# A change to a kernel

A Trainium2 kernel in raw Bass. Each change is traced through the code before it is run; then its result is given, and at the end why.

## The inputs

The reference program's inputs, by name, type and shape:

~~~text
x: float32 [64, 64, 128]
ctx_1024: float32 [64, 64, 128]
itok_BxS_8_8191: int32 [64, 64]
itok_BxS2_1_8191: int32 [64, 64]
mask_BxS2_if0: int32 [64, 64]
mask_BxSxS2_if1: int32 [64, 64, 64]
g_xattn: float32 [4]
g_ffn: float32 [4]
L0_xattn_Wq: float32 [128, 1024]
L0_xattn_bq: float32 [1024]
L0_xattn_Wk: float32 [128, 1024]
L0_xattn_bk: float32 [1024]
L0_xattn_Wv: float32 [128, 1024]
L0_xattn_bv: float32 [1024]
L0_xattn_Wu: float32 [1024, 128]
L0_xattn_bu: float32 [128]
L0_ffn_rw1: float32 [128, 512]
L0_ffn_rb1: float32 [512]
L0_ffn_rw2: float32 [512, 8]
L0_ffn_rb2: float32 [8]
L0_ffn_ew1: float32 [8, 128, 512]
L0_ffn_eb1: float32 [8, 512]
L0_ffn_ew2: float32 [8, 512, 128]
L0_ffn_eb2: float32 [8, 128]
L1_xattn_w_q: float32 [128, 128]
L1_xattn_b_q: float32 [128]
L1_xattn_w_k: float32 [128, 128]
L1_xattn_b_k: float32 [128]
L1_xattn_w_v: float32 [128, 128]
L1_xattn_b_v: float32 [128]
L1_xattn_w_o: float32 [128, 128]
L1_xattn_b_o: float32 [128]
L1_ffn_router_DE: float32 [128, 8]
L1_ffn_w1_eDF: float32 [8, 128, 352]
L1_ffn_w3_eDF: float32 [8, 128, 352]
L1_ffn_w2_eFD: float32 [8, 352, 128]
L1_ffn_ws1_DF: float32 [128, 352]
L1_ffn_ws3_DF: float32 [128, 352]
L1_ffn_ws2_FD: float32 [352, 128]
L2_xattn_Wk: float32 [128, 128]
L2_xattn_bk: float32 [128]
L2_xattn_Wv: float32 [128, 128]
L2_xattn_bv: float32 [128]
L2_xattn_Wq: float32 [128, 128]
L2_xattn_bq: float32 [128]
L2_xattn_Woff: float32 [80, 128]
L2_xattn_boff: float32 [80]
L2_xattn_Wo: float32 [128, 128]
L2_xattn_bo: float32 [128]
L2_ffn_gate_w: float32 [8, 128]
L2_ffn_we_gate: float32 [8, 128, 128]
L2_ffn_we_up: float32 [8, 128, 128]
L2_ffn_we_down: float32 [8, 128, 128]
L2_ffn_ws_gate: float32 [256, 128]
L2_ffn_ws_up: float32 [256, 128]
L2_ffn_ws_down: float32 [128, 256]
L3_xattn_W_q: float32 [128, 128]
L3_xattn_W_k: float32 [128, 128]
L3_xattn_W_v: float32 [128, 128]
L3_xattn_W_o: float32 [128, 128]
L3_ffn_gate_w: float32 [8, 128]
L3_ffn_gate_b: float32 [8]
L3_ffn_w1: float32 [8, 512, 128]
L3_ffn_b1: float32 [8, 512]
L3_ffn_w2: float32 [8, 128, 512]
L3_ffn_b2: float32 [8, 128]
~~~

## The kernel

This version passes the check below. Parts that the changes do not touch are left out, as marked.

~~~python
from contextlib import ExitStack
import numpy as np
import concourse.bass as bass
from concourse import mybir
ALU = mybir.AluOpType
ACT = mybir.ActivationFunctionType
AX = mybir.AxisListType
F32 = mybir.dt.float32
I32 = mybir.dt.int32
P = 128
B, S, D = 64, 64, 128
NT = B * S // P
# ... lines 13 to 15 left out
H = 16
HP = H // 2
# ... lines 18 to 33 left out
CONST, NCONST = layout(("ident", P), ("before", P), ("ones", P), ("iota8", E), ("iota64", S),
                       ("slopes", H), ("headmask", 4), ("refloc", H * NK))
ROWS, NROWS = layout(("bv0", 1024), ("bu0", D), ("bv1", D), ("bo1", D), ("bv2", D), ("boff", H * NK),
                     ("bo2", D), ("g", 8))
COLS, NCOLS = layout(("bq0", 8), ("bk0", 8), ("bq1", 1), ("bk1", 1), ("bq2", 1), ("bk2", 1), ("rb1", 4),
                     ("rb2", 1), ("eb1", E * 4), ("gb3", 1), ("b13", E * 4), ("eb2", D), ("b23", D))
WA0, NWA0 = layout(("q", 1024), ("k", 1024), ("v", 1024), ("u", 1024))
WSA, NWSA = layout(("q1", D), ("k1", D), ("v1", D), ("o1", D), ("q2", D), ("k2", D), ("v2", D),
                   ("off2", H * NK), ("o2", D), ("q3", D), ("k3", D), ("v3", D), ("o3", D))
WF0, NWF0 = layout(("rw1", 512), ("rw2", 4 * E), ("w1", E * 512), ("w2", E * 512))
WF1, NWF1 = layout(("router", E), ("w1", 9 * F1), ("w3", 9 * F1), ("w2", 9 * 3 * D))
WF2, NWF2 = layout(("router", E), ("w1", 10 * D), ("w3", 10 * D), ("w2", 10 * D))
# ... lines 46 to 64 left out
x_updated ln_stats_done ln_aggr_done ln_shifted ln_guessed newton_steps xn_centred xn_ready xn_turned xt_group_ready xt_tile_ready
ctx_staged q_projected k_projected v_projected q_ready k_ready v_ready kexp_ready scores_ready scores_copied
row_max_ready scores_centred exp_ready exp_sum_ready exp_recip_ready probs_ready probs_turned probs_t_ready
heads_summed heads_ready heads_scaled qs_ready ks_ready vs_projected cdup_staged vm_ready sum_plus_one heads_turned heads_t_ready out_projected x_biased
# ... lines 69 to 74 left out
route_steps mask_ready prefix_ready comb_ready xg_ready xg_turned xg_t_ready pe_passed dve_passed pool_passed""".split()
def flamingo(nc, x_in, ctx_t, wa0, wsa, wf0, wf1, wf2, wf3, rows_in, cols_in, consts_in, mask2, qpos, kpos, maskq,
             out, stop_after=8):
    with ExitStack() as stack:
        def sb(name, width, dt=F32):
            return stack.enter_context(nc.sbuf_tensor(name, [P, width], dt))
        sem = {n: stack.enter_context(nc.semaphore(n)) for n in SEMAPHORES}
        x_sb = sb("x_sb", NT * D)
        xt_sb = sb("xt_sb", NT * P)
        ctx_sb = sb("ctx_sb", NT * P)
        xn_sb = sb("xn_sb", NT * D)
# ... lines 86 to 92 left out
        gbias_sb = sb("gbias_sb", 3 * D)
# ... lines 94 to 105 left out
        xb_sb = sb("xb_sb", D)
        arena = sb("arena", 10700)
        ps = stack.enter_context(nc.psum_tensor("ps", [P, 4096], F32))
# ... lines 109 to 117 left out
        ident = const("ident")
        def bank(n, a=0, b=512):
# ... lines 120 to 136 left out
        vm = [cut(HP * 32) for _ in range(2)]
        ex = [cut(1024) for _ in range(2)]
        pt, ob, obt = cut(1024), cut(P), cut(P)
# ... lines 140 to 151 left out
        def need(eng, name, value):
            if not (isinstance(value, int) and value <= 0):
                eng.wait_ge(sem[name], value)
        def hold(eng, name):
            eng.sem_inc(sem[name], 1)
        def x_tiles(t, w):
            return x_sb[:, bass.ds(t * D, w * D)]
        def ln_dve(dve, n, t, w, first=False):
            if isinstance(n, int) and n < NG or first:
                need(dve, "x_loaded", 16)
            else:
                need(dve, "x_updated", n - NG + 1)
            need(dve, "xn_ready", n)
            hold(dve, "dve_passed")
            for u in range(w):
                i = dve.bn_stats(stats_sb[:, 6 * u:6 * u + 6], x_sb[:, bass.ds((t + u) * D, D)])
            i.then_inc(sem["ln_stats_done"], 1)
            need(dve, "ln_stats_done", n + 1)
            hold(dve, "dve_passed")
# ... lines 171 to 175 left out
            dve.tensor_scalar(newt_sb[:, 0:w], var, EPS, None, ALU.add).then_inc(sem["ln_shifted"], 1)
# ... lines 177 to 180 left out
            dve.tensor_scalar(rstd_sb[:, 0:w].bitcast(I32), shift_sb[:, 0:w], -1.0, float(0x5F3759DF),
                              ALU.mult, ALU.add).then_inc(sem["ln_guessed"], 1)
        def ln_pool(pool, n, t, w, keep=False):
            need(pool, "ln_guessed", n + 1)
            y, v, a = rstd_sb[:, 0:w], newt_sb[:, 0:w], shift_sb[:, 0:w].bitcast(F32)
            for k in range(3):
                pool.tensor_tensor(a, y, y, ALU.mult).then_inc(sem["newton_steps"], 1)
                need(pool, "newton_steps", 12 * n + 4 * k + 1)
                pool.tensor_tensor(a, a, v, ALU.mult).then_inc(sem["newton_steps"], 1)
                need(pool, "newton_steps", 12 * n + 4 * k + 2)
                hold(pool, "pool_passed")
                pool.tensor_scalar(a, a, -0.5, 1.5, ALU.mult, ALU.add).then_inc(sem["newton_steps"], 1)
                need(pool, "newton_steps", 12 * n + 4 * k + 3)
                pool.tensor_tensor(y, y, a, ALU.mult).then_inc(sem["newton_steps"], 1)
                need(pool, "newton_steps", 12 * n + 4 * k + 4)
            need(pool, "xn_turned", n)
            hold(pool, "pool_passed")
            def wide(a):
                return a.unsqueeze(2).broadcast_to([P, w, D])
            def rows_of(a):
                return a.rearrange("p (w d) -> p w d", d=D)
            mean = moments_sb[:, 0:2 * w].rearrange("p (w c) -> p w c", c=2)[:, :, 0]
            xns = rows_of(xns_sb[:, 0:w * D])
            pool.tensor_tensor(xns, rows_of(x_tiles(t, w)), wide(mean), ALU.subtract).then_inc(sem["xn_centred"], 1)
            need(pool, "xn_centred", n + 1)
            if keep:
                pool.tensor_tensor(rows_of(xn_sb[:, bass.ds(t * D, w * D)]), xns, wide(y), ALU.mult)
            pool.tensor_tensor(xns, xns, wide(y), ALU.mult).then_inc(sem["xn_ready"], 1)
        def updates(n):
            return n - NG + 1
        def ln_pe(pe, n, out_ps, w):
            need(pe, "xn_ready", n + 1)
            for u in range(w):
                i = pe.transpose(out_ps[:, u * P:(u + 1) * P], xns_sb[:, u * D:(u + 1) * D], ident)
            i.then_inc(sem["xn_turned"], 1)
        def ln_act(act, n, out_ps, t, w):
            need(act, "xn_turned", n + 1)
            act.activation(xt_sb[:, bass.ds(t * P, w * P)], out_ps[:, 0:w * P], ACT.Copy).then_inc(
                sem["xt_group_ready" if w == GT else "xt_tile_ready"], w)
        def ln_number_attn(layer, t):
# ... lines 221 to 229 stand in the diff
                u = i * 2 + first
                step(u, first % 2)
                step(u + 1, (first + 1) % 2)
            for u in range(last, NT + lag):
                step(u, u % 2)
        def on(u, back):
            return not isinstance(u, int) or 0 <= u - back < NT
        def a0_w(name):
            return view(slab1, WA0, name)
        Q0 = ps[:, 0:1024]
        K0 = ps[:, 1024:2048]
        T0 = ps[:, 2048:3072]
        S0 = ps[:, 3072:4096]
        def a0_pe(pe):
            need(pe, "wa0_loaded", 16)
            def step(u, p):
                cur, old = on(u, 0), on(u, 1)
                t = u - 1
                if cur:
# ... lines 249 to 251 left out
                    for c in range(8):
                        i = pe.matmul(Q0[:, c * P:(c + 1) * P], a0_w("q")[:, c * P:(c + 1) * P],
                                      xt_sb[:, bass.ds(u * P, P)], start=True, stop=True)
# ... lines 255 to 260 left out
                if old:
                    need(pe, "probs_ready", t + 1)
                    need(pe, "x_updated", updates(ln_number_attn(0, t - 1)))
                    need(pe, "xt_tile_ready", t - 1)
                    for c in range(8):
                        i = pe.transpose(T0[:, c * P:(c + 1) * P], e0[1 - p][:, c * P:(c + 1) * P], ident)
                    i.then_inc(sem["probs_turned"], 1)
                if cur:
# ... lines 269 to 275 left out
                    hold(pe, "pe_passed")
# ... lines 277 to 283 left out
                if old:
                    need(pe, "v_ready", t + 1)
                    need(pe, "probs_t_ready", t + 1)
                    hold(pe, "pe_passed")
# ... lines 288 to 295 left out
                if on(u, 2):
                    if old:
                        need(pe, "probs_t_ready", t + 1)
                    need(pe, "xt_tile_ready", u - 2)
                    ln_pe(pe, ln_number_attn(0, u - 2), T0[:, 512:640], 1)
# ... lines 301 to 306 left out
            steps(pe, 2, step)
        def a0_dve(dve):
            def evict(src, dst, bias, ready, full, t):
                need(dve, full, t + 1)
                dve.tensor_tensor(dst.rearrange("p (c t) -> p c t", c=8), src.rearrange("p (c t) -> p c t", c=8),
                                  bias, ALU.add).then_inc(sem[ready], 1)
            def step(u, p):
                t = u - 1
                if on(u, 1):
                    o = e0[1 - p].rearrange("p (h t) -> p h t", h=H)
                    need(dve, "exp_ready", t + 1)
                    need(dve, "probs_ready", t)
                    dve.tensor_reduce(rs_sb[:, H:2 * H], o, AX.X, ALU.add).then_inc(sem["exp_sum_ready"], 1)
                    need(dve, "exp_sum_ready", t + 1)
                    dve.reciprocal(rs_sb[:, 2 * H:3 * H], rs_sb[:, H:2 * H]).then_inc(sem["exp_recip_ready"], 1)
# ... lines 322 to 332 left out
                if on(u, 1):
                    n = ln_number_attn(0, t)
                    need(dve, "out_projected", t + 1)
                    need(dve, "x_biased", t + 1)
                    dve.scalar_tensor_tensor(x_tiles(t, 1), T0[:, 0:P], gain_sb[:, 0:1], xb_sb[:], ALU.mult,
                                             ALU.add).then_inc(sem["x_updated"], 1)
                    ln_dve(dve, n, t, 1)
            steps(dve, 2, step)
        def a0_act(act):
            def step(u, p):
                t = u - 1
                if on(u, 1):
                    need(act, "probs_turned", t + 1)
                    act.activation(pt0, T0, ACT.Copy).then_inc(sem["probs_t_ready"], 1)
                if on(u, 0):
                    need(act, "scores_centred", u + 1)
                    act.activation(e0[p], e0[p], ACT.Exp, scale=HD0 ** -0.5).then_inc(sem["exp_ready"], 1)
                if on(u, 1):
                    need(act, "heads_summed", t + 1)
                    act.activation(ot0.rearrange("p (c b q) -> p b c q", c=8, b=2),
                                   K0.rearrange("p (b c q) -> p b c q", b=2, c=8),
                                   ACT.Copy).then_inc(sem["heads_ready"], 1)
                if on(u, 2):
                    ln_act(act, ln_number_attn(0, u - 2), T0[:, 512:640], u - 2, 1)
            steps(act, 2, step)
        def a0_pool(pool):
            def stage(t, p):
                need(pool, "v_projected", t - 1)
                pool.tensor_copy(c0[p], ctx_sb[:, bass.ds(t * P, P)]).then_inc(sem["ctx_staged"], 1)
            def step(u, p):
                if isinstance(u, int) and u == 0:
                    stage(0, 0)
                if on(u, 1):
                    t, o = u - 1, e0[1 - p].rearrange("p (h t) -> p h t", h=H)
                    need(pool, "exp_recip_ready", t + 1)
# ... lines 368 to 371 left out
                if on(u, 1):
                    need(pool, "x_updated", updates(ln_number_attn(0, t - 1)))
                    hold(pool, "pool_passed")
                    pool.tensor_tensor(xb_sb[:], x_sb[:, bass.ds(t * D, D)], gbias_sb[:, 0:D],
                                       ALU.add).then_inc(sem["x_biased"], 1)
                    ln_pool(pool, ln_number_attn(0, t), t, 1)
            steps(pool, 2, step)
        USED_IN = dict(qs_ready=(1, 2, 3), ks_ready=(1, 2, 3), kexp_ready=(1, 2, 3), heads_scaled=(1, 2, 3),
                       heads_turned=(1, 2, 3), heads_t_ready=(1, 2, 3), biased_ready=(3,), bias_scaled=(3,),
                       vs_projected=(1, 3), cdup_staged=(1, 2, 3), vm_ready=(1, 2, 3), scores_centred=(0, 1, 3),
                       scores_ready=(0, 1, 2, 3), row_max_ready=(0, 1, 3), exp_ready=(0, 1, 3),
                       exp_sum_ready=(0, 1, 3), exp_recip_ready=(0, 1, 3), probs_turned=(0, 1, 2, 3),
                       probs_t_ready=(0, 1, 2, 3), heads_summed=(0, 1, 2, 3), out_projected=(0, 1, 2, 3),
                       x_biased=(0, 1, 2), sum_plus_one=(3,),
# ... lines 386 to 390 left out
        def tile_need(eng, layer, name, tiles):
            need(eng, name, tiles + NT * sum(l < layer for l in USED_IN[name]))
        XB = bank(0)
        SB = ps[:, 512:2560].rearrange("p (r x) -> p r x", r=4)[:, :, 0:256]
        PTB = ps[:, 2560:3584]
# ... lines 396 to 400 left out
        def narrow_project(pe, L, u, p):
            pe.matmul(XB[:, 0:P], w_attn(L, "q"), xt_sb[:, bass.ds(u * P, P)], start=True, stop=True)
            pe.matmul(XB[:, P:2 * P], w_attn(L, "k"), ctx_sb[:, bass.ds(u * P, P)], start=True, stop=True)
            for b in range(2):
                i = pe.matmul(XB[:, 256 + b * P:256 + (b + 1) * P], cdup[p][:, b * P:(b + 1) * P],
                              w_attn(L, "v"), start=True, stop=True)
            i.then_inc(sem["vs_projected"], 1)
        def narrow_scores(pe, p):
            for r in range(4):
                rows = slice(32 * r, 32 * r + 32)
                for b in range(2):
                    i = pe.matmul(SB[64 * b:64 * b + 64, r, :], qt[p][rows, 64 * b:64 * b + 64],
                                  kexp[p][rows, 256 * b:256 * b + 256], start=True, stop=True)
            i.then_inc(sem["scores_ready"], 1)
        def narrow_heads(pe, L, t, old_p):
            tile_need(pe, L, "vm_ready", t + 1)
            need(pe, "x_updated", updates(ln_number_attn(L, t - 1)))
            for c in range(HP):
# ... lines 419 to 427 stand in the diff
            tile_need(act, L, "vs_projected", u + 1)
            for dst, at, name, done in ((qt[p], 0, "bq", "qs_ready"), (kt[p], P, "bk", "ks_ready")):
                if L == 3:
                    i = act.activation(dst, XB[:, at:at + P], ACT.Copy)
                else:
                    i = act.activation(dst, XB[:, at:at + P], ACT.Identity, bias=col(f"{name}{L}"))
                i.then_inc(sem[done], 1)
        def narrow_values(dve, L, u, p):
            tile_need(dve, L, "ks_ready", u + 1)
            hold(dve, "dve_passed")
            for h2, r in enumerate(halves()):
                dst = vm[p][r].rearrange("p (c b h d) -> p h b c d", c=HP, b=2, h=2)[:, h2]
                src = XB[r, 256:512].rearrange("p (b c h d) -> p h b c d", b=2, c=HP, h=2)[:, h2]
                if L == 3:
                    i = dve.tensor_copy(dst, src)
                else:
                    bv = row(f"bv{L}")[r].rearrange("p (c h d) -> p h c d", c=HP, h=2)[:, h2]
                    i = dve.tensor_tensor(dst, src, bv.unsqueeze(1).broadcast_to([64, 2, HP, HD]), ALU.add)
            i.then_inc(sem["vm_ready"], 1)
        def narrow_scale(dve, L, t, recip):
            tile_need(dve, L, "heads_summed", t + 1)
            for b, r in enumerate(halves()):
                i = dve.tensor_tensor(ob[r].rearrange("p (c h d) -> p c h d", c=HP, h=2),
                                      OB[r, 0:256].rearrange("p (c b h d) -> p b c h d", c=HP, b=2, h=2)[:, b],
                                      recip[r].rearrange("p (c h) -> p c h", h=2).unsqueeze(3).broadcast_to(
                                          [64, HP, 2, HD]), ALU.mult)
            i.then_inc(sem["heads_scaled"], 1)
        def narrow_update(dve, L, t):
            tile_need(dve, L, "out_projected", t + 1)
            if L == 3:
                res = x_tiles(t, 1)
            else:
                tile_need(dve, L, "x_biased", t + 1)
                res = xb_sb[:]
            dve.scalar_tensor_tensor(x_tiles(t, 1), OB[:, 384:512], gain_sb[:, L:L + 1], res, ALU.mult,
                                     ALU.add).then_inc(sem["x_updated"], 1)
            ln_dve(dve, ln_number_attn(L, t), t, 1)
        def narrow_stage(pool, L, t, p):
            tile_need(pool, L, "vs_projected", t - 1)
            pool.tensor_copy(cdup[p].rearrange("p (b c t) -> p b c t", b=2, c=2),
                             ctx_sb[:, bass.ds(t * P, P)].rearrange("p (b t) -> p b t", b=2).unsqueeze(2).broadcast_to(
                                 [P, 2, 2, S])).then_inc(sem["cdup_staged"], 1)
        def narrow_expand(pool, L, u, p):
            tile_need(pool, L, "ks_ready", u + 1)
            pool.tensor_tensor(kexp[p].rearrange("p (b h t) -> p b h t", b=2, h=4),
# ... lines 473 to 485 stand in the diff
        def a13_pe(L):
# ... lines 487 to 505 stand in the diff
                        tile_need(pe, L, "biased_ready" if L == 3 else "scores_centred", u)
# ... lines 507 to 541 stand in the diff
                zero_values(dve)
# ... lines 543 to 548 stand in the diff
                                          ALU.add).then_inc(sem["exp_sum_ready"], 1)
                        tile_need(dve, L, "exp_sum_ready", t + 1)
                        if L == 3:
                            dve.tensor_scalar(rs_sb[:, H:2 * H], rs_sb[:, H:2 * H], 1.0, None, ALU.add).then_inc(
# ... lines 553 to 561 stand in the diff
                        if L == 3:
                            tile_need(dve, L, "bias_scaled", u + 1)
                            dve.scalar_tensor_tensor(flat, s4, float(np.float32(HD ** -0.5)),
                                                     prod[p].rearrange("p (r x) -> p r x", r=4), ALU.mult,
                                                     ALU.add).then_inc(sem["biased_ready"], 1)
                            tile_need(dve, L, "biased_ready", u + 1)
                            s4 = flat
                        heads = s4.rearrange("p r (h t) -> p r h t", h=4)
                        dve.tensor_reduce(rs_sb[:, 0:H].rearrange("p (r h) -> p r h", r=4), heads, AX.X,
                                          ALU.max).then_inc(sem["row_max_ready"], 1)
                        tile_need(dve, L, "row_max_ready", u + 1)
# ... lines 573 to 582 stand in the diff
                tile_need(pool, L, "biased_ready", t - 1)
                hold(pool, "pool_passed")
                pool.tensor_tensor(prod[p].rearrange("p (h t) -> p h t", h=H),
                                   const("slopes").unsqueeze(2).broadcast_to([P, H, S]),
                                   xn_sb[:, bass.ds(t * S, S)].unsqueeze(1).broadcast_to([P, H, S]),
                                   ALU.mult).then_inc(sem["bias_scaled"], 1)
            def program(pool):
                if L == 3:
                    need(pool, "dist_steps", 4)
# ... lines 592 to 608 stand in the diff
        wbuf = slab0[:, NWF2:NWF2 + NSAMP * S]
        product = xn_sb[:, 0:NSAMP * S // 2]
        pos, samp, wgt, offs, base = o80[0], o80[1], o80[2], o80[3], o80[4]
        tmp = [o80[5], o80[6]]
        kscore = prod
        def a2_pe(pe):
            need(pe, "wsa_loaded", 16)
            need(pe, "xt_group_ready", 3 * NT)
            def step(u, p):
                t = u - 2
                need(pe, "xt_tile_ready", u - 3 + 2 * NT)
                if on(u, 1):
                    tile_need(pe, 2, "offsets_ready", u)
                if on(u, 0):
                    tile_need(pe, 2, "kexp_ready", u)
                    pe.matmul(XB[:, 0:P], w_attn(2, "q"), xt_sb[:, bass.ds(u * P, P)], start=True, stop=True)
                    pe.matmul(XB[:, P:2 * P], w_attn(2, "k"), ctx_sb[:, bass.ds(u * P, P)], start=True,
                              stop=True).then_inc(sem["qk_projected"], 1)
                if on(u, 2):
                    tile_need(pe, 2, "cdup_staged", t + 1)
                    hold(pe, "pe_passed")
                    if on(u, 0):
                        tile_need(pe, 2, "ks_ready", u + 1)
                        hold(pe, "pe_passed")
                    for b in range(2):
                        i = pe.matmul(XB[:, 256 + b * P:256 + (b + 1) * P], cdup[p][:, b * P:(b + 1) * P],
                                      w_attn(2, "v"), start=True, stop=True)
                    i.then_inc(sem["values_projected"], 1)
                if on(u, 0):
                    tile_need(pe, 2, "qs_ready", u + 1)
                    tile_need(pe, 2, "ks_ready", u + 1)
                    if on(u, 2):
                        tile_need(pe, 2, "vm_ready", t + 1)
                    hold(pe, "pe_passed")
                    pe.matmul(XB[:, 0:NSAMP], qt[p], w_attn(2, "off"), start=True, stop=True).then_inc(
                        sem["offsets_projected"], 1)
                    tile_need(pe, 2, "kexp_ready", u + 1)
                    tile_need(pe, 2, "scores_copied", u)
                    hold(pe, "pe_passed")
                    narrow_scores(pe, p)
                if on(u, 2):
                    tile_need(pe, 2, "hat_weighted_pool", t + 1)
                    tile_need(pe, 2, "hat_weighted_dve", t + 1)
                    tile_need(pe, 2, "probs_t_ready", t)
                    for c in range(HP):
                        for k in range(NK):
                            at = (c * NK + k) * P
                            i = pe.matmul(PTB[:, c * P:(c + 1) * P], wbuf[:, at:at + P], ident, start=k == 0,
                                          stop=k == NK - 1)
# ... lines 658 to 663 stand in the diff
                        tile_need(pe, 2, "offsets_ready", u + 1)
                    elif on(u, 2):
                        tile_need(pe, 2, "vm_ready", t + 1)
                    ln_pe(pe, ln_number_attn(2, u - 3), XB, 1)
            steps(pe, 3, step)
        def a2_act(act):
            def step(u, p):
                t = u - 2
                if on(u, 0):
                    tile_need(act, 2, "qk_projected", u + 1)
                    act.activation(qt[p], XB[:, 0:P], ACT.Identity, bias=col("bq2")).then_inc(sem["qs_ready"], 1)
                    act.activation(kt[p], XB[:, P:2 * P], ACT.Identity, bias=col("bk2")).then_inc(sem["ks_ready"], 1)
                    tile_need(act, 2, "scores_ready", u + 1)
                    tile_need(act, 2, "product_ready", 2 * (u - 1))
                    act.activation(kscore[p].rearrange("p (r x) -> p r x", r=4), SB, ACT.Copy,
# ... lines 679 to 681 left out
                if on(u, 2):
                    tile_need(act, 2, "probs_turned", t + 1)
                    act.activation(pt, PTB, ACT.Copy).then_inc(sem["probs_t_ready"], 1)
# ... lines 685 to 690 left out
                if on(u, 2):
                    tile_need(act, 2, "heads_turned", t + 1)
                    act.activation(obt, OB[:, 256:384], ACT.Copy).then_inc(sem["heads_t_ready"], 1)
                if on(u, 3):
                    ln_act(act, ln_number_attn(2, u - 3), XB, u - 3, 1)
            steps(act, 3, step)
        def a2_dve(dve):
            zero_values(dve)
            dve.tensor_tensor(base, row("boff"), const("refloc"), ALU.add).then_inc(sem["base_ready"], 1)
            need(dve, "attention_zeroed", 2)
            need(dve, "base_ready", 1)
            def samples(u, p, half):
                n = NSAMP // 2
                hs = slice(half * n * S, (half + 1) * n * S)
                dve.tensor_tensor(product.rearrange("p (h k j) -> p h k j", h=HP, k=NK),
                                  hat[1 - p][:, hs].rearrange("p (h k j) -> p h k j", h=HP, k=NK),
                                  kscore[1 - p][:, half * 512:half * 512 + 512].rearrange(
                                      "p (h j) -> p h j", h=HP).unsqueeze(2).broadcast_to([P, HP, NK, S]),
                                  ALU.mult).then_inc(sem["product_ready"], 1)
                tile_need2(dve, "product_ready", u - 1, half)
                dve.tensor_reduce(samp[:, half * n:(half + 1) * n], product.rearrange("p (s j) -> p s j", j=S), AX.X,
                                  ALU.add).then_inc(sem["sampled_half"], 1)
            def tile_need2(eng, name, t, half):
                need(eng, name, t * 2 + half + 1)
            def step(u, p):
                t = u - 2
                if on(u, 2):
                    tile_need(dve, 2, "values_projected", t + 1)
                    for h2, r in enumerate(halves()):
                        dst = vm[p][r].rearrange("p (c b h d) -> p h b c d", c=HP, b=2, h=2)[:, h2]
                        src = XB[r, 256:512].rearrange("p (b c h d) -> p h b c d", b=2, c=HP, h=2)[:, h2]
                        bv = row("bv2")[r].rearrange("p (c h d) -> p h c d", c=HP, h=2)[:, h2]
                        i = dve.tensor_tensor(dst, src, bv.unsqueeze(1).broadcast_to([64, 2, HP, HD]), ALU.add)
                    i.then_inc(sem["vm_ready"], 1)
                if on(u, 0):
                    tile_need(dve, 2, "offsets_projected", u + 1)
                    tile_need(dve, 2, "positions_ready", u)
                    dve.tensor_tensor(offs, XB[:, 0:NSAMP], base, ALU.add).then_inc(sem["offsets_ready"], 1)
# ... lines 729 to 739 left out
                if on(u, 1):
# ... lines 741 to 750 left out
                    dve.tensor_reduce(rs_sb[:, H:2 * H], s3, AX.X, ALU.add).then_inc(sem["sampled_sum"], 1)
# ... lines 752 to 759 left out
                    tile_need(dve, 2, "probs_turned", u - 1)
                    weight(dve, 1 - p, PAIRS_POOL, HP).then_inc(sem["hat_weighted_dve"], 1)
                if on(u, 2):
                    tile_need(dve, 2, "heads_summed", t + 1)
                    for b, r in enumerate(halves()):
                        i = dve.tensor_copy(ob[r].rearrange("p (c h d) -> p c h d", c=HP, h=2),
                                            OB[r, 0:256].rearrange("p (c b h d) -> p b c h d", c=HP, b=2, h=2)[:, b])
                    i.then_inc(sem["heads_scaled"], 1)
                    narrow_update(dve, 2, t)
            steps(dve, 3, step)
        def weight(eng, p, c0, c1):
            for h2 in range(2):
                def part(a, order):
                    return a.rearrange(order, c=HP, h=2, k=NK)[:, c0:c1, h2]
                i = eng.tensor_tensor(part(wbuf, "p (c k h j) -> p c h k j"),
# ... lines 775 to 778 left out
        def a2_pool(pool):
            def positions(u):
# ... lines 781 to 785 left out
                m = lens_sb[:, bass.ds(u, 1)].broadcast_to([P, NSAMP])
                rm = rlens_sb[:, bass.ds(u, 1)].broadcast_to([P, NSAMP])
# ... lines 788 to 790 left out
                hold(pool, "pool_passed")
                done(pool.tensor_tensor(a, offs, rm, ALU.mult))
                hold(pool, "pool_passed")
                done(pool.tensor_scalar(a, a, MAGIC, -MAGIC, ALU.add, ALU.add))
                hold(pool, "pool_passed")
                done(pool.tensor_tensor(a, a, m, ALU.mult))
                done(pool.tensor_tensor(a, offs, a, ALU.subtract))
                hold(pool, "pool_passed")
                done(pool.tensor_tensor(b, a, m, ALU.mult))
                hold(pool, "pool_passed")
                done(pool.tensor_scalar(b, b, 0.0, None, ALU.is_lt))
                hold(pool, "pool_passed")
                done(pool.tensor_tensor(b, b, m, ALU.mult))
                done(pool.tensor_tensor(a, a, b, ALU.add))
                hold(pool, "pool_passed")
                pool.tensor_scalar(pos, a, float(np.float32(S / (S - 1))), -0.5, ALU.mult, ALU.add).then_inc(
                    sem["positions_ready"], 1)
            def step(u, p):
                if on(u, 0):
                    narrow_expand(pool, 2, u, p)
                    positions(u)
                if on(u, 2):
                    t = u - 2
                    need(pool, "x_updated", updates(ln_number_attn(2, t - 1)))
                    hold(pool, "pool_passed")
                    pool.tensor_tensor(xb_sb[:], x_sb[:, bass.ds(t * D, D)], gbias_sb[:, 2 * D:3 * D],
                                       ALU.add).then_inc(sem["x_biased"], 1)
                if on(u, 3):
                    ln_pool(pool, ln_number_attn(2, u - 3), u - 3, 1)
                if on(u, 1):
                    t = u - 1
                    tile_need(pool, 2, "values_projected", t - 1)
                    pool.tensor_copy(cdup[1 - p].rearrange("p (b c t) -> p b c t", b=2, c=2),
                                     ctx_sb[:, bass.ds(t * P, P)].rearrange("p (b t) -> p b t", b=2).unsqueeze(
                                         2).broadcast_to([P, 2, 2, S])).then_inc(sem["cdup_staged"], 1)
                    tile_need(pool, 2, "weights_ready", u)
                    weight(pool, 1 - p, 0, PAIRS_POOL).then_inc(sem["hat_weighted_pool"], 1)
            steps(pool, 3, step)
        def distances(dve):
# ... lines 830 to 842 left out
            dve.tensor_tensor(keys, keys, masked, ALU.add).then_inc(sem["dist_steps"], 1)
# ... lines 844 to 861 left out
        def hidden_set_free(f, g, e):
            if isinstance(g, int) and g == 0 and e < f.sets:
# ... lines 864 to 870 left out
        def route_pe(pe, f):
            L = f.layer
            need(pe, f"w{L}_loaded", 16)
            need(pe, "xt_tile_ready", (L + 1) * NT)
            with pe.Fori(0, NG) as g:
                G = g + L * NG
                if L == 0:
                    for c in range(4):
                        i = pe.matmul(bank(c), w_of(f, "rw1")[:, c * P:(c + 1) * P],
                                      xt_sb[:, bass.ds(g * GW, GW)], start=True, stop=True)
# ... lines 881 to 885 left out
                else:
                    i = pe.matmul(LT[0:E, :], w_of(f, "router"), xt_sb[:, bass.ds(g * GW, GW)], start=True, stop=True)
                i.then_inc(sem["logits_t_full"], 1)
                need(pe, "logits_t_ready", G + 1)
                hold(pe, "pe_passed")
                for u in range(GT):
                    i = pe.transpose(TT[:, u * E:(u + 1) * E], lgt[0:E, u * P:(u + 1) * P], ident[0:E, 0:E])
# ... lines 893 to 900 left out
        def route_act(act, f):
            L = f.layer
            with act.Fori(0, NG) as g:
# ... lines 904 to 913 left out
                else:
                    act.activation(lgt[0:E, :], LT[0:E, :], ACT.Copy).then_inc(sem["logits_t_ready"], 1)
# ... lines 916 to 922 left out
        def route_dve(dve, f):
            L = f.layer
            with dve.Fori(0, NG) as g:
                need(dve, "logits_turned", g + (L * NG + 1))
                dve.tensor_copy(logit_sb[:, bass.ds(g * (GT * E), GT * E)], TT[:, 0:GT * E]).then_inc(
# ... lines 928 to 941 left out
            if f.softmax:
                link(dve.tensor_tensor(v(rt[1]), v(logit_sb), wide(small[0]), ALU.subtract))
                need(dve, "route_exp_ready", 1 if L == 0 else 2)
                if f.softmax == "all":
                    link(dve.tensor_reduce(small[1], v(rt[1]), AX.X, ALU.add))
# ... lines 947 to 950 left out
            def one_hot(dst, values):
                link(dve.tensor_tensor(v(rt[4]), v(values), wide(small[0]), ALU.is_lt))
                link(dve.scalar_tensor_tensor(v(rt[5]), v(rt[4]), BIG, iota, ALU.mult, ALU.add))
# ... lines 954 to 957 left out
            if f.topk == 2:
                link(dve.scalar_tensor_tensor(v(rt[6]), v(rt[2]), -3.0e38, v(keys), ALU.mult, ALU.add))
                link(dve.tensor_reduce(small[0], v(rt[6]), AX.X, ALU.max))
                one_hot(rt[7], rt[6])
                dve.tensor_tensor(rt[3], rt[2], rt[7], ALU.add).then_inc(sem["mask_ready"], 1)
# ... lines 963 to 968 left out
            link(dve.tensor_reduce(small[1], v(rt[4]), AX.X, ALU.add))
            if f.softmax == "all":
                link(dve.tensor_scalar(small[1], small[1], 1e-20, None, ALU.add))
# ... lines 972 to 977 left out
            while s < NT:
                link(dve.tensor_tensor(b[:, s * E:], a[:, s * E:], a[:, :(NT - s) * E], ALU.add))
                link(dve.tensor_copy(b[:, :s * E], a[:, :s * E]))
                a, b, s = b, a, 2 * s
            link(dve.tensor_tensor(a, a, LT[:, 0:NT * E], ALU.add))
# ... lines 983 to 997 left out
        def groups(eng, body):
            body(0)
            with eng.Fori(1, NG) as g:
                body(g)
        def ffn_pe(pe, f):
# ... lines 1003 to 1005 left out
            def turn(g):
                need(pe, "xt_group_ready", g * GT + (L + 1) * NT)
                ln_pe(pe, ln_number_ffn(L, g), LT, GT)
            def body(g):
# ... lines 1010 to 1017 left out
                def first(e):
                    for c, (c0_, w) in enumerate(f.chunks):
# ... lines 1020 to 1023 left out
                        rhs = xgt if (L == 1 and e < E) else xt_sb[:, bass.ds(g * GW, GW)]
# ... lines 1025 to 1031 left out
                def second(e):
# ... lines 1033 to 1035 left out
                    for u in range(GT):
                        for c, (_, w) in enumerate(f.chunks):
                            i = pe.matmul(yb[:, u * P:(u + 1) * P],
                                          hid[(e % f.sets) * nc_ + c][0:w, u * P:(u + 1) * P],
                                          w_of(f, "w2")[0:w, (e * nc_ + c) * D:(e * nc_ + c + 1) * D],
                                          start=c == 0, stop=c == nc_ - 1)
                    i.then_inc(sem["expert_summed"], 1)
                if f.bias:
                    n = g + bias_before[L]
                    need(pe, "comb_staged", G + 1)
                    for u in range(GT):
                        i = pe.transpose(TT[0:E, u * P:(u + 1) * P], combs[:, u * E:(u + 1) * E], ident)
# ... lines 1048 to 1054 left out
                if L == 1:
                    need(pe, "xg_ready", g + 1)
                    for u in range(GT):
                        i = pe.transpose(TT[:, u * P:(u + 1) * P], xg[:, u * P:(u + 1) * P], ident)
# ... lines 1059 to 1071 left out
        def ffn_act(act, f):
# ... lines 1073 to 1075 left out
            def body(g):
                G = g + L * NG
                if f.bias:
                    n = g + bias_before[L]
                    need(act, "comb_turned", n + 1)
                    act.activation(cbt[0:E, :], TT[0:E, :], ACT.Copy).then_inc(sem["comb_t_ready"], 1)
                if L == 1:
                    need(act, "xg_turned", g + 1)
                    act.activation(xgt, TT, ACT.Copy).then_inc(sem["xg_t_ready"], 1)
# ... lines 1085 to 1103 left out
        def ffn_dve(dve, f):
            L, nc_, J = f.layer, len(f.chunks), f.jobs
            k0 = 4 * NG if L == 0 else 0
            def body(g):
# ... lines 1108 to 1112 left out
                dve.tensor_copy(combs[:], comb_sb[:, bass.ds(g * (GT * E), GT * E)]).then_inc(sem["comb_staged"], 1)
# ... lines 1114 to 1122 left out
                def add(e):
# ... lines 1124 to 1149 left out
                dve.scalar_tensor_tensor(xs, acc, gain_sb[:, 4 + L:5 + L], xs, ALU.mult, ALU.add).then_inc(
                    sem["x_updated"], 1)
# ... lines 1152 to 1179 left out
        def setup_lens(dve):
            need(dve, "mask2_loaded", 32)
            dve.tensor_reduce(lens_sb[:], xn_sb[:, 0:NT * S].bitcast(I32).rearrange("p (n t) -> p n t", t=S), AX.X,
                              ALU.add).then_inc(sem["setup_steps"], 1)
            need(dve, "setup_steps", 1)
            dve.tensor_scalar(lens_sb[:], lens_sb[:], -1.0, float(S - 1), ALU.mult, ALU.add).then_inc(
# ... lines 1186 to 1194 left out
        def _(sp):
# ... lines 1196 to 1206 left out
                need(sp, "xt_tile_ready", NT)
# ... lines 1208 to 1212 left out
                need(sp, "xt_tile_ready", 3 * NT)
# ... lines 1214 to 1220 left out
            if base:
                with sp.Fori(0, NG) as g:
                    need(sp, "x_updated", g + base)
                    sp.dma_start(out[:, bass.ds(g * GW, GW)], x_sb[:, bass.ds(g * GW, GW)]).then_inc(
                        sem["stored"], 16)
                need(sp, "stored", 16 * NG)
            else:
# ... lines 1228 to 1230 left out
                sp.dma_start(out, x_sb[:]).then_inc(sem["stored"], 16)
                need(sp, "stored", 16)
        @block.tensor
        def _(pe):
            need(pe, "consts_loaded", 16)
            def first(g):
# ... lines 1237 to 1369 left out
~~~

## The check

Each version is built for the chip and then run in the instruction-level simulator with its race detector on. The run must end, and the outputs must be finite and agree with the reference within bounds. A version can fail by a data race, a semaphore race, a deadlock, NaN or inf, wrong values, a read of memory that it has not written, or a refusal by the build. The simulator fills memory that was never written with NaN and refuses most reads of bytes that still belong to an earlier tile.

## Change 1, to the kernel above

~~~diff
--- before.py
+++ after.py
@@ -221,9 +221,9 @@
             return NG + (NT + NG) * layer + t
         def ln_number_ffn(layer, g):
             return NG + (NT + NG) * layer + NT + g
-        def steps(eng, lag, step):
+        def steps(eng, lag, step, ahead=0):
             first = lag + 1
-            last = first + (NT - first) // 2 * 2
+            last = first + (NT - ahead - first) // 2 * 2
             for u in range(first):
                 step(u, u % 2)
             with eng.Fori(0, (last - first) // 2) as i:
@@ -419,9 +419,10 @@
                 i = pe.matmul(OB[:, c * 32:(c + 1) * 32], pt[:, c * P:(c + 1) * P],
                               vm[old_p][:, c * 32:(c + 1) * 32], start=True, stop=True)
             i.then_inc(sem["heads_summed"], 1)
-        def narrow_output(pe, L, t):
+        def narrow_turn_heads(pe, L, t):
             tile_need(pe, L, "heads_scaled", t + 1)
             pe.transpose(OB[:, 256:384], ob, ident).then_inc(sem["heads_turned"], 1)
+        def narrow_output(pe, L, t):
             tile_need(pe, L, "heads_t_ready", t + 1)
             pe.matmul(OB[:, 384:512], obt, w_attn(L, "o"), start=True, stop=True).then_inc(sem["out_projected"], 1)
         def narrow_evict_qk(act, L, u, p):
@@ -473,13 +474,11 @@
                                kt[p].rearrange("p (b t) -> p b t", b=2).unsqueeze(2).broadcast_to([P, 2, 4, S]),
                                const("headmask").unsqueeze(1).unsqueeze(3).broadcast_to([P, 2, 4, S]),
                                ALU.mult).then_inc(sem["kexp_ready"], 1)
-        def narrow_pool_tail(pool, L, t):
-            if L != 3:
-                need(pool, "x_updated", updates(ln_number_attn(L, t - 1)))
-                hold(pool, "pool_passed")
-                pool.tensor_tensor(xb_sb[:], x_sb[:, bass.ds(t * D, D)], gbias_sb[:, L * D:(L + 1) * D],
-                                   ALU.add).then_inc(sem["x_biased"], 1)
-            ln_pool(pool, ln_number_attn(L, t), t, 1, keep=L == 1)
+        def narrow_bias_rows(pool, L, t):
+            need(pool, "x_updated", updates(ln_number_attn(L, t - 1)))
+            hold(pool, "pool_passed")
+            pool.tensor_tensor(xb_sb[:], x_sb[:, bass.ds(t * D, D)], gbias_sb[:, L * D:(L + 1) * D],
+                               ALU.add).then_inc(sem["x_biased"], 1)
         def zero_values(dve):
             dve.memset(vm[0], 0.0)
             dve.memset(vm[1], 0.0).then_inc(sem["attention_zeroed"], 1)
@@ -487,19 +486,16 @@
             def program(pe):
                 need(pe, "wsa_loaded", 16)
                 need(pe, "xt_group_ready", (L + 1) * NT)
+                def project(t, p):
+                    tile_need(pe, L, "cdup_staged", t + 1)
+                    tile_need(pe, L, "ks_ready", t)
+                    tile_need(pe, L, "vm_ready", t)
+                    narrow_project(pe, L, t, p)
                 def step(u, p):
-                    t = u - 1
-                    if on(u, 0):
-                        tile_need(pe, L, "cdup_staged", u + 1)
-                        tile_need(pe, L, "vm_ready", u)
-                        need(pe, "xt_tile_ready", u - 2 + L * NT)
-                        narrow_project(pe, L, u, p)
-                    if on(u, 1):
-                        tile_need(pe, L, "exp_ready", t + 1)
-                        tile_need(pe, L, "probs_t_ready", t)
-                        for c in range(HP):
-                            i = pe.transpose(PTB[:, c * P:(c + 1) * P], ex[1 - p][:, c * P:(c + 1) * P], ident)
-                        i.then_inc(sem["probs_turned"], 1)
+                    if isinstance(u, int) and u == 0:
+                        project(0, 0)
+                    if on(u, 2):
+                        narrow_turn_heads(pe, L, u - 2)
                     if on(u, 0):
                         tile_need(pe, L, "qs_ready", u + 1)
                         tile_need(pe, L, "kexp_ready", u + 1)
@@ -507,35 +503,46 @@
                         hold(pe, "pe_passed")
                         narrow_scores(pe, p)
                     if on(u, 2):
-                        if on(u, 0):
-                            tile_need(pe, L, "vm_ready", u + 1)
+                        narrow_output(pe, L, u - 2)
+                    if on(u, 3):
+                        tile_need(pe, L, "probs_t_ready", u - 1 if on(u, 2) else NT)
+                        if not on(u, 2):
+                            need(pe, "xt_tile_ready", u - 3 + L * NT)
+                        ln_pe(pe, ln_number_attn(L, u - 3), PTB, 1)
+                    if on(u, -1):
+                        project(u + 1, 1 - p)
+                    if on(u, 1):
+                        t = u - 1
+                        tile_need(pe, L, "exp_ready", t + 1)
+                        tile_need(pe, L, "probs_t_ready", t)
                         need(pe, "xt_tile_ready", u - 2 + L * NT)
-                        ln_pe(pe, ln_number_attn(L, u - 2), XB, 1)
-                    if on(u, 1):
+                        for c in range(HP):
+                            i = pe.transpose(PTB[:, c * P:(c + 1) * P], ex[1 - p][:, c * P:(c + 1) * P], ident)
+                        i.then_inc(sem["probs_turned"], 1)
                         tile_need(pe, L, "probs_t_ready", t + 1)
                         narrow_heads(pe, L, t, 1 - p)
-                        narrow_output(pe, L, t)
-                steps(pe, 2, step)
+                steps(pe, 3, step, 2)
             return program
         def a13_act(L):
             def program(act):
                 def step(u, p):
-                    t = u - 1
-                    if on(u, 0):
-                        narrow_evict_qk(act, L, u, p)
-                    if on(u, 1):
-                        tile_need(act, L, "probs_turned", t + 1)
-                        act.activation(pt, PTB, ACT.Copy).then_inc(sem["probs_t_ready"], 1)
+                    if isinstance(u, int) and u == 0:
+                        narrow_evict_qk(act, L, 0, 0)
                     if on(u, 2):
-                        ln_act(act, ln_number_attn(L, u - 2), XB, u - 2, 1)
-                    if on(u, 1):
-                        tile_need(act, L, "heads_turned", t + 1)
+                        tile_need(act, L, "heads_turned", u - 1)
                         act.activation(obt, OB[:, 256:384], ACT.Copy).then_inc(sem["heads_t_ready"], 1)
+                    if on(u, 3):
+                        ln_act(act, ln_number_attn(L, u - 3), PTB, u - 3, 1)
+                    if on(u, -1):
+                        narrow_evict_qk(act, L, u + 1, 1 - p)
                     if on(u, 0):
                         tile_need(act, L, "scores_centred", u + 1)
                         act.activation(ex[p], ex[p], ACT.Exp, scale=1.0 if L == 3 else HD ** -0.5).then_inc(
                             sem["exp_ready"], 1)
-                steps(act, 2, step)
+                    if on(u, 1):
+                        tile_need(act, L, "probs_turned", u)
+                        act.activation(pt, PTB, ACT.Copy).then_inc(sem["probs_t_ready"], 1)
+                steps(act, 3, step, 2)
             return program
         def a13_dve(L):
             def program(dve):
@@ -543,6 +550,8 @@
                 need(dve, "attention_zeroed", {1: 1, 3: 3}[L])
                 def step(u, p):
                     t = u - 1
+                    if isinstance(u, int) and u == 0:
+                        narrow_values(dve, L, 0, 0)
                     if on(u, 1):
                         tile_need(dve, L, "exp_ready", t + 1)
                         dve.tensor_reduce(rs_sb[:, H:2 * H], ex[1 - p].rearrange("p (h t) -> p h t", h=H), AX.X,
@@ -553,9 +562,7 @@
                                 sem["sum_plus_one"], 1)
                             tile_need(dve, L, "sum_plus_one", t + 1)
                         dve.reciprocal(rs_sb[:, 2 * H:3 * H], rs_sb[:, H:2 * H]).then_inc(sem["exp_recip_ready"], 1)
-                        tile_need(dve, L, "exp_recip_ready", t + 1)
                     if on(u, 0):
-                        narrow_values(dve, L, u, p)
                         tile_need(dve, L, "scores_ready", u + 1)
                         s4 = SB
                         flat = ex[p].rearrange("p (r x) -> p r x", r=4)
@@ -573,10 +580,14 @@
                         dve.tensor_tensor(ex[p].rearrange("p (r h t) -> p r h t", r=4, h=4), heads,
                                           rs_sb[:, 0:H].rearrange("p (r h) -> p r h", r=4).unsqueeze(3).broadcast_to(
                                               [P, 4, 4, S]), ALU.subtract).then_inc(sem["scores_centred"], 1)
+                    if on(u, 2):
+                        narrow_update(dve, L, u - 2)
                     if on(u, 1):
+                        tile_need(dve, L, "exp_recip_ready", t + 1)
                         narrow_scale(dve, L, t, rs_sb[:, 2 * H:3 * H])
-                        narrow_update(dve, L, t)
-                steps(dve, 2, step)
+                    if on(u, -1):
+                        narrow_values(dve, L, u + 1, 1 - p)
+                steps(dve, 3, step, 2)
             return program
         def a13_pool(L):
             def bias_of(pool, t, p):
@@ -592,17 +603,21 @@
                 def step(u, p):
                     if isinstance(u, int) and u == 0:
                         narrow_stage(pool, L, 0, 0)
+                        narrow_expand(pool, L, 0, 0)
+                        narrow_stage(pool, L, 1, 1)
                         if L == 3:
                             bias_of(pool, 0, 0)
-                    if on(u, 0):
-                        narrow_expand(pool, L, u, p)
+                    if on(u, -2):
+                        narrow_stage(pool, L, u + 2, p)
                     if on(u, -1):
-                        narrow_stage(pool, L, u + 1, 1 - p)
                         if L == 3:
                             bias_of(pool, u + 1, 1 - p)
-                    if on(u, 1):
-                        narrow_pool_tail(pool, L, u - 1)
-                steps(pool, 2, step)
+                        narrow_expand(pool, L, u + 1, 1 - p)
+                    if on(u, 2):
+                        ln_pool(pool, ln_number_attn(L, u - 2), u - 2, 1, keep=L == 1)
+                    if on(u, 1) and L != 3:
+                        narrow_bias_rows(pool, L, u - 1)
+                steps(pool, 3, step, 2)
             return program
         PAIRS_POOL = 5
         NSAMP = H * NK
@@ -658,6 +673,7 @@
                     i.then_inc(sem["probs_turned"], 1)
                     tile_need(pe, 2, "probs_t_ready", t + 1)
                     narrow_heads(pe, 2, t, p)
+                    narrow_turn_heads(pe, 2, t)
                     narrow_output(pe, 2, t)
                 if on(u, 3):
                     if on(u, 0):
~~~

### Trace

1. Hunks in order.
- `steps` gains `ahead=0`, which changes only `last`.
- `narrow_output` splits, and the `heads_turned` transpose becomes `narrow_turn_heads` (OB columns 256:384).
- `narrow_pool_tail` becomes `narrow_bias_rows` (xb_sb); `ln_pool` is now called by the program.
- a13_pe: `project(u+1)` runs one tile ahead into XB (bank 0), the normalised transpose moves from XB to PTB (columns 2560:3584, banks 5 and 6), and turn/output run at u-2.
- a13_act: q/k eviction one tile ahead, heads eviction at u-2, `ln_act` at u-3 from PTB.
- a13_dve: `narrow_values` one ahead, `narrow_update` at u-2, and the `exp_recip_ready` wait moves to just before `narrow_scale`.
- a13_pool: staging two ahead, expand one ahead, `ln_pool` at u-2, bias rows at u-1.
- a2_pe: calls `narrow_turn_heads` before `narrow_output`.

2. Loop bounds. NT = 4096/128 = 32. With lag 3 and ahead 2, first = 4 and last = 4 + 26 = 30, so u = 0..3 are unrolled, u = 4..29 looped and u = 30..34 unrolled. In the loop `on` is always true; the furthest index is u+2 = 31, and the oldest is u-3 = 1. The loop starts even, so p = u % 2 holds. For lag 2 and ahead 0, last stays 31. The bounds are right.

3. Bank 0. Can `project(u+1)` overwrite XB while tile u is being evicted? It waits for `ks_ready` u+1 and `vm_ready` u+1, so both evictions of tile u have ended; the q eviction precedes the k one on ScalarE, whose queue is strict FIFO in the Trainium skill's TensorE page. Can ScalarE and VectorE read bank 0 together? `narrow_values` for tile u+1 waits for `ks_ready` u+2, so no. The removed `xt_tile_ready` wait guarded XB against the normalised transpose, which no longer lives there.

4. PTB. At u, `ln_pe` for u-3 waits `probs_t_ready` u-1, so the ScalarE copy of tile u-2 has ended. The softmax transposes for u-1 then wait `xt_tile_ready` u-2 + L*NT, which is exactly the eviction of u-3. Values at u=3: 2, then 1 + L*NT. At u=32: 31, then 30 + L*NT. At u=33 no softmax transposes follow; LN 30 waits `probs_t_ready` 32. At u=34 the branch waits NT = 32 and `xt_tile_ready` 31 + L*NT, which is LN 30 evicted. `ln_act` for 30 and 31 run at u=33 and 34. No uncovered pair of accesses is left.

5. OB. Its definition is in left-out lines, but the order can be checked whatever its bank. At u: turn(u-2) waits `heads_scaled` u-1; ScalarE copies after `heads_turned`; output(u-2) waits `heads_t_ready`; VectorE updates after `out_projected`; `narrow_heads(u-1)` waits `x_updated` at (NT+NG)*L + (u-1), which is the update of u-2; `narrow_scale(u-1)` follows `heads_summed`. Each access waits for the one before it, on one chain. The PSUM page of the Trainium skill makes simultaneous access by two engines to a bank and quadrant an error; this chain admits none within OB.

6. SBUF pairs.
- qt[1-p], kt[1-p]: eviction of u+1 waits `vs_projected` u+2, issued after scores(u-1), which itself waited `kexp_ready` u, so the GpSimd reader of kt is finished too. MATMULs complete in program order per the Trainium skill's TensorE page.
- kexp[1-p]: expand(u+1) waits `ks_ready` u+2, behind the same projection.
- cdup[p]: stage(u+2) waits `vs_projected` u+1, meaning tiles 0..u projected; tile u is the previous user. Stage(1,1) waits for no in-layer projection, but follows expand(0), which waits for this layer's `ks_ready` 1.
- vm[1-p]: values(u+1) follows scale(u-1) on VectorE, which waited `heads_summed` u; that is the last reader of tile u-1.
- ob: scale(u-1) comes after update(u-2), which waited for the output of u-2, behind its transpose.
- obt: overwritten after `heads_turned` u-1, behind output(u-3).
- pt: overwritten after `probs_turned` u, behind heads(u-2).
- ex[p]: VectorE writes at u after `scores_ready` u+1; tile u-2's transposes were already acknowledged by `probs_t_ready` u-1 on TensorE.

7. Does the moved reciprocal wait leave `rs_sb` exposed? `tile_need(dve, L, "exp_recip_ready", t + 1)` stands directly before its only consumer, `narrow_scale`. Row max uses columns 0:H, the sum H:2H and the reciprocal 2H:3H, so scores(u) in between does not overwrite it. Closed.

8. xb_sb and prod. Bias rows for u-1 wait `x_updated` through update(u-2), the previous reader; update(u-1) one step later waits `x_biased` u. Layer 3 skips bias rows and uses `res = x_tiles(t, 1)`. For prod, bias_of(u+1) waits `biased_ready` u, so tile u-1 of that parity is consumed. SB in layer 3 is guarded by `biased_ready` u, and VectorE reads SB only in that operation.

9. Deadlock, start. PE: project 0 (`cdup_staged` 1), scores 0, project 1 (`cdup_staged` 2, `ks_ready` 1, `vm_ready` 1). Pool stages 0, expands 0 once `ks_ready` is 1, and stages 1; ScalarE evicts 0 first; VectorE makes values 0 first. In layer 3 `bias_of(0)` follows and VectorE then has `bias_scaled` 1. Everything proceeds.

10. Deadlock, middle u. TensorE's turn, scores, output and LN need scale(u-2), kexp(u), q(u), `scores_centred` u and xn(u-3), all from step u-1, plus ScalarE's first operation of step u. Project(u+1) needs stage(u+1) and values(u), also step u-1. Pool's expand(u+1) waits on that projection and precedes `ln_pool(u-2)`, which TensorE wants only at u+1. `ln_pool(u-2)` needs `xn_turned` for u-3, issued in step u before projection. VectorE's update(u-2) needs output(u-2), earlier in TensorE's step u, and x_biased from pool step u-1. ScalarE's exp(u) needs scores already issued. No edge points backwards.

11. Drain. u=31 has no projection; u=32 makes heads 31, scale 31 and bias rows 31; u=33 turns, outputs and updates 31, and the pool normalises it; u=34 transposes and evicts it. Every counter ends at 32 per layer, so `USED_IN` offsets still hold. `route_pe` waits `xt_tile_ready` (L+1)*NT, the last eviction, and TensorE has by then issued everything else.

12. a2 calls the two halves back to back, the same instructions as before. No other printed caller uses `narrow_pool_tail`. No new buffer or operand type appears; PTB is 1024 fp32 wide and the transpose takes 128.

13. Weighing. No fault was found. The riskiest new access is the normalised transpose into PTB; `tile_need(pe, L, "probs_t_ready", u - 1 if on(u, 2) else NT)` closes it on one side and `need(pe, "xt_tile_ready", u - 2 + L * NT)` on the other. The forecast is a pass, with left-out lines as the remaining doubt.

Verdict before the run: it passes the check (chance of passing: 88 in 100).

### Result

The version passed the check.

## Why change 1 passed

A near version failed with a data race:

~~~text
PsumBankConflict: PSUM bank conflict (core 0): PE WRITE(ps) and the earlier Activation READ(ps) both use PSUM bank 5, partitions 0-31, and nothing orders them: the earlier instruction is Activation instruction #642 and engine PE is only synchronized with Activation instructions through #641.
Prior Instruction I-4879 : ACT Activation wait:S[xn_turned]>=79 out=[dt.float32@xt_sb_set+3840:[[4096, 128], [1, 128]]] in=[dt.float32@ps_set+2560:[[4096, 128], [1, 128]], 0, 1, 0] func=ActivationFunctionType.Copy  update:S[xt_tile_ready]++1
[cut]
~~~

From that version to this one:

~~~diff
--- before.py
+++ after.py
@@ -507,4 +507,6 @@
                     if on(u, 3):
                         tile_need(pe, L, "probs_t_ready", u - 1 if on(u, 2) else NT)
+                        if not on(u, 2):
+                            need(pe, "xt_tile_ready", u - 3 + L * NT)
                         ln_pe(pe, ln_number_attn(L, u - 3), PTB, 1)
                     if on(u, -1):
~~~

The step most likely to break is the drain at u = 34. The normalised transposes share PTB, `ps[:, 2560:3584]`, whose first 128 columns lie in bank 5. From u = 3 to 32 the softmax transposes wait for `xt_tile_ready` at `u - 2 + L * NT`, so the tile u-3 copy has left PTB.

At u = 33, `on(u, 1)` is false. `ln_pe` turns tile 30 and no softmax transposes follow. At u = 34, `probs_t_ready` at NT = 32 is already met and says nothing about that copy. Only `if not on(u, 2):` with `need(pe, "xt_tile_ready", u - 3 + L * NT)`, 31 + L*NT, holds tile 31's transpose until tile 30 is evicted.

The near version lacks exactly those two lines. Its message names a ScalarE read at `ps_set+2560` writing `xt_sb_set+3840`, which is 30 * 128, tile 30, against a TensorE write in bank 5. The part of the message shown prints no TensorE instruction; the two added lines act only at u = 34, directly before tile 31's transpose, and with them the check passes. `S[xn_turned]>=79` fits layer 1 if NG is 8 (its line is left out). The message states the rule: nothing orders the two accesses to one bank. The PSUM page of the Trainium skill agrees that two engines on one bank and quadrant collide.

The trace in hindsight. The forecast was right. Step 4 decided it: it walked the drain and closed u = 34 with `xt_tile_ready` at 31 + L*NT, "which is LN 30 evicted"; 34 - 3 = 31 agrees. Step 13 cites the steady-state wait for PTB, while the drain line that the near version lacked is in step 4. Step 5 could not see OB's left-out definition and checked only the order within OB, and step 13 kept left-out lines as a doubt; the simulator pass settles both for this check. A chip was not run.

To carry over. When a PSUM region becomes shared between two pipelined uses and one use's wait protects the other, walk the drain trips where that use no longer runs and find the wait that replaces it.
